# A change to a kernel

A Trainium2 kernel in raw Bass. Each change is traced through the code before it is run; then its result is given, and at the end why.

## The inputs

From the reference program:

~~~python
kernel_name = 'mk_gnn_ffn_d1_gnn_r8_4c4149'
~~~

The reference program's inputs, by name, type and shape:

~~~text
x: float32 [6250, 256]
src: int32 [100000]
dst: int32 [100000]
edge_weight1: float32 [100000, 1]
L0_gnn_mW1: float32 [513, 256]
L0_gnn_mb1: float32 [256]
L0_gnn_ln_g: float32 [256]
L0_gnn_ln_b: float32 [256]
L0_gnn_mW2: float32 [256, 256]
L0_gnn_mb2: float32 [256]
L0_gnn_uW1: float32 [512, 256]
L0_gnn_ub1: float32 [256]
L0_gnn_uW2: float32 [256, 256]
L0_gnn_ub2: float32 [256]
L0_ffn_router_w: float32 [8, 256]
L0_ffn_w1: float32 [8, 256, 256]
L0_ffn_b1: float32 [8, 256]
L0_ffn_w2: float32 [8, 256, 256]
L0_ffn_b2: float32 [8, 256]
~~~

## The kernel

This version passes the check below. Parts that the changes do not touch are left out, as marked.

~~~python
from contextlib import ExitStack
import concourse.bass as bass
from concourse import mybir
F32 = mybir.dt.float32
F32R = mybir.dt.float32r
BF16 = mybir.dt.bfloat16
I32 = mybir.dt.int32
U32 = mybir.dt.uint32
ALU = mybir.AluOpType
ACT = mybir.ActivationFunctionType
AX_X = mybir.AxisListType.X
ds = bass.ds
P = 128
D = 256
KC = D // P
NODES = 6250
EDGES = 100000
EXPERTS = 8
LN_EPS = 1e-5
BIN = P - 2
BINS = -(-NODES // BIN)
# ... lines 22 to 25 left out
RING = 6
GROUPS = -(-(EDGES // GROUP + BINS) // RING) * RING
TILES = 2 * GROUPS
SLOTS = TILES * P
WORDS = 4
# ... lines 31 to 33 left out
NAMES = ["x", "src", "dst", "edge_weight1", "L0_gnn_mW1", "L0_gnn_mb1", "L0_gnn_ln_g", "L0_gnn_ln_b", "L0_gnn_mW2",
         "L0_gnn_mb2", "L0_gnn_uW1", "L0_gnn_ub1", "L0_gnn_uW2", "L0_gnn_ub2", "L0_ffn_router_w", "L0_ffn_w1",
         "L0_ffn_b1", "L0_ffn_w2", "L0_ffn_b2"]
def hold(engine, semaphore, value):
    engine.wait_ge(semaphore, value)
    engine.nop(nofuse=True)
# ... lines 40 to 43 left out
def gnn_ffn(nc, t, out):
    with ExitStack() as whole:
        whole.enter_context(nc.allow_non_contiguous_dma("small transposed parameters"))
        node_rows = whole.enter_context(nc.sbuf_tensor("node_rows", [P, BINS, D], F32))
        dram = {
            "b_rows": nc.dram_tensor("b_rows", (BINS * BIN, D), F32).ap(),
            "u_rows": nc.dram_tensor("u_rows", (BINS * BIN, D), F32).ap(),
            "xh_rows": nc.dram_tensor("xh_rows", (BINS * BIN, D), F32).ap(),
            "sorted_edges": nc.dram_tensor("sorted_edges", (SLOTS, WORDS), F32).ap(),
            "group_bins": nc.dram_tensor("group_bins", (4 * (P - 3),), I32).ap(),
        }
        ident = whole.enter_context(nc.sbuf_tensor("ident", [P, P], F32))
        with ExitStack() as edges:
            kept = {
                "a_at": nc.sbuf_base,
                "a_hi": edges.enter_context(nc.sbuf_tensor("a_hi", [P, BINS, D], F32R)),
                "a_lo": edges.enter_context(nc.sbuf_tensor("a_lo", [P, BINS, D], F32R)),
                "slots": edges.enter_context(nc.sbuf_tensor("slots", [P, TILES, WORDS], F32)),
                "w2_hi": edges.enter_context(nc.sbuf_tensor("w2_hi", [P, KC, D], F32R)),
                "w2_lo": edges.enter_context(nc.sbuf_tensor("w2_lo", [P, KC, D], F32R)),
                "c3": edges.enter_context(nc.sbuf_tensor("c3", [P, D], BF16)),
                "ones3": edges.enter_context(nc.sbuf_tensor("ones3", [P, P], BF16)),
                "iota": edges.enter_context(nc.sbuf_tensor("iota", [P, P], F32)),
            }
            nodes_and_sort(nc, t, dram, node_rows, ident, kept)
            messages(nc, dram, node_rows, ident, kept)
# ... lines 70 to 79 stand in the diff
        def sb(name, shape, dt=F32):
            return ctx.enter_context(nc.sbuf_tensor(name, shape, dt))
        def sem(name):
            return ctx.enter_context(nc.semaphore(name))
        def psum(name):
            return ctx.enter_context(nc.psum_tensor(name, [P, 512], F32))
        pay = sb("pay", [P, EC, WORDS])
        row_of = sb("row_of", [P, EC], I32)
# ... lines 88 to 92 left out
        before = sb("before", [P, P])
# ... lines 94 to 111 left out
        with ExitStack() as early:
            w2 = early.enter_context(nc.sbuf_tensor("w2", [P, KC, D], F32))
        b_out = sb("b_out", [P, 2, D])
        at = [kept["a_at"]]
        def early_sb(name, shape, dt=F32):
            size = 4
            for n in shape[1:]:
                size *= n
            where = at[0]
            at[0] += -(-size // 32) * 32
            return nc.alloc_sbuf_tensor_at(name, shape, dt, offset=where)
# ... lines 123 to 127 left out
        at[0] = kept["a_at"] + 4 * BINS * D
# ... lines 129 to 173 left out
        h_ready = sem("h_ready")
# ... lines 175 to 182 left out
        block = ctx.enter_context(nc.Block())
        n_params = 13
        NQ = P - 3
        STEPS = 5 * BINS + 6
        @block.sync
        def _(sp):
# ... lines 189 to 194 left out
            sp.dma_start(node_rows[0:LAST, BINS - 1, :], t["x"][(BINS - 1) * BIN:, :]).then_inc(x_in, 16)
            sp.wait_ge(cleared, 1)
            sp.dma_start(dram["sorted_edges"].rearrange("(p t) w -> p t w", p=P), slots[:]).then_inc(filled, 16)
            sp.wait_ge(table_ready, 1)
            sp.dma_start(dram["group_bins"].rearrange("(p j) -> p j", p=NQ), gbin_i[0:NQ, :]).then_inc(table_out, 16)
# ... lines 200 to 208 left out
            with sp.Fori(0, BINS // 2) as j:
                for k in range(2):
                    i = 2 * j + k
                    sp.wait_ge(outs_ready, 3 * i + 3)
                    for buf, name in ((b_out, "b_rows"), (u_out, "u_rows"), (xh_out, "xh_rows")):
                        sp.dma_start(dram[name][ds(i * BIN, BIN), :], buf[0:BIN, k, :]).then_inc(outs_stored[k], 16)
            for k in range(2):
                sp.wait_ge(scattered[k], 16 * EC // 2)
            sp.dma_start(slots[:], dram["sorted_edges"].rearrange("(p t) w -> p t w", p=P)).then_inc(sorted_in, 16)
# ... lines 218 to 224 left out
        def _(pool):
            nc.gpsimd.memset(ident[:], 0.0).then_inc(pool_consts, 1)
# ... lines 227 to 238 left out
            def stage_and_scatter(j, k, first):
# ... lines 240 to 242 left out
                nc.gpsimd.tensor_copy(stage_row[0:EP, k, :], row_of[0:EP, ds(s * SC, SC)]).then_inc(staged, 1)
                nc.gpsimd.tensor_copy(stage_pay[0:EP, k], pay[0:EP, ds(s * SC, SC), :]).then_inc(staged, 1)
# ... lines 245 to 264 left out
        def _(act):
            mw1, uw1 = t["L0_gnn_mW1"], t["L0_gnn_uW1"]
            for dst, src in ((w1a, by_chunks(mw1[0:D, :])), (w1b, by_chunks(mw1[D:2 * D, :])),
                             (u1a, by_chunks(uw1[0:D, :])), (w2, by_chunks(t["L0_gnn_mW2"]))):
                act.dma_start(dst[:], src).then_inc(params_in, 16)
            for dst, name in ((b1_all, "L0_gnn_mb1"), (ub1_all, "L0_gnn_ub1"), (ub2_all, "L0_gnn_ub2")):
                act.dma_start(dst[:], one_row(t[name]).broadcast_to([P, D])).then_inc(params_in, 16)
            act.dma_start(wc[:], mw1[2 * D:2 * D + 1, :]).then_inc(params_in, 16)
            act.dma_start(crow[0:1, 0, :], one_row(t["L0_gnn_mb2"])).then_inc(params_in, 16)
            for dst, name in ((gcol, "L0_gnn_ln_g"), (bcol, "L0_gnn_ln_b")):
                for c in range(KC):
                    act.dma_start(dst[:, c:c + 1], t[name][c * P:(c + 1) * P].rearrange("(p o) -> p o", o=1)
                                  ).then_inc(params_in, 16)
            def copies(i, k, first):
                act.wait_ge(h_turned, i + 1)
                if not first:
                    act.wait_ge(node_mul, i - 1)
                nc.scalar.activation(ht[:, k], ps_t[k][:, 0:KC * BIN].rearrange("p (c n) -> p c n", c=KC),
                                     ACT.Copy).then_inc(ht_ready, 1)
                hold(act, node_mul, i + 1)
                nc.scalar.activation(a_hi[0:BIN, ds(i, 1), :], ps_a[0:BIN, 0:D].rearrange("p (o f) -> p o f", o=1),
                                     ACT.Copy).then_inc(a_hi_ready, 1)
            copies(0, 0, True)
            copies(1, 1, True)
            with act.Fori(1, BINS // 2) as j:
                for k in range(2):
                    copies(2 * j + k, k, False)
        @block.tensor
        def _(pe):
# ... lines 294 to 298 left out
            for c in range(KC):
                mm = pe.matmul(ps_c[0:1, 0:D], bcol[:, c:c + 1], w2[:, c, :], start=(c == 0), stop=(c == KC - 1))
            mm.then_inc(c_mul, 1)
            def products(i, k, first):
                pe.wait_ge(h_ready, i + 1)
# ... lines 304 to 311 left out
                for ps, w in ((ps_a, w1a), (ps_b, w1b), (ps_u, u1a)):
                    for c in range(KC):
                        mm = pe.matmul(ps[0:BIN, 0:D], ht[:, k, c, :], w[:, c, :], start=(c == 0),
# ... lines 315 to 482 left out
def messages(nc, dram, node_rows, ident, kept):
    a_hi, a_lo, slots, iota = kept["a_hi"], kept["a_lo"], kept["slots"], kept["iota"]
    w2_hi, w2_lo, c3, ones3 = kept["w2_hi"], kept["w2_lo"], kept["c3"], kept["ones3"]
    with ExitStack() as ctx:
        def sb(name, shape, dt=F32):
            return ctx.enter_context(nc.sbuf_tensor(name, shape, dt))
        def sem(name):
            return ctx.enter_context(nc.semaphore(name))
# ... lines 491 to 494 left out
        rows = [sb(f"rows{r}", [P, 2, D]) for r in range(RING)]
# ... lines 496 to 503 left out
        def psum(name, n=2, width=512):
            return [ctx.enter_context(nc.psum_tensor(f"{name}{k}", [P, width], F32)) for k in range(n)]
# ... lines 506 to 509 left out
        ps_agg = ctx.enter_context(nc.psum_tensor("ps_agg", [P, 512], F32))
# ... lines 511 to 527 left out
        hi_ready = sem("hi_ready")
        lo_ready = sem("lo_ready")
# ... lines 530 to 532 left out
        added = sem("added")
        block = ctx.enter_context(nc.Block())
        def pipeline(engine, step, last):
            for n in range(2 * RING):
                step(n // RING, n % RING, lambda d: n - d >= 0)
            with engine.Fori(2, GROUPS // RING) as j:
                for r in range(RING):
                    step(j, r, lambda d: True)
            for n in range(GROUPS, GROUPS + last):
                step(n // RING, n % RING, lambda d: n - d < GROUPS)
        @block.sync
        def _(sp):
            sp.dma_start(group_bin[:], one_row(dram["group_bins"])).then_inc(table_in, 16)
            sp.wait_ge(table_in, 16)
        @block.gpsimd
        def _(pool):
            nc.gpsimd.memset(half[:], -0.5).then_inc(start, 1)
            pool.wait_ge(start, 1)
            def step(j, r, live):
                n = RING * j + r
                if live(0):
                    if live(RING):
                        hold(pool, rows_turned, n - RING + 1)
                    nc.gpsimd.tensor_copy(dst_row[:, r, :], slots[:, ds(2 * n, 2), 0].bitcast(I32)
                                          ).then_inc(dst_ready, 1)
                    hold(pool, dst_ready, n + 1)
                    for i in range(2):
                        nc.gpsimd.indirect_dma_start(
                            rows[r][:, i, :], None, dram["b_rows"],
                            bass.IndirectOffsetOnAxis(ap=dst_row[:, r, i:i + 1], axis=0)).then_inc(b_landed[r], 16)
                if live(2):
                    g, q = n - 2, (r - 2) % RING
                    hold(pool, stats_ready, g + 1)
                    nc.gpsimd.tensor_scalar(mv[:, q, :, 1], mv[:, q, :, 1], LN_EPS, None, ALU.add
                                            ).then_inc(eps_added, 1)
                    pool.wait_ge(eps_added, g + 1)
                    nc.gpsimd.tensor_tensor(rstd[:, q, :], mv[:, q, :, 1], half[:], ALU.pow).then_inc(rstd_ready, 1)
            pipeline(pool, step, 2)
        @block.scalar
        def _(act):
            def step(j, r, live):
                n = RING * j + r
                if live(3):
                    g, q = n - 3, (r - 3) % RING
                    act.wait_ge(shift_ready, g + 1)
                    for i in range(2):
                        nm = nc.scalar.activation(rows[q][:, i, :], rows[q][:, i, :], ACT.Identity,
                                                  bias=shift[:, q, i:i + 1], scale=rstd[:, q, i:i + 1])
# ... lines 581 to 588 left out
                if live(0):
# ... lines 590 to 593 left out
                    nc.scalar.activation(onehot_t[:, k], ps_oh[:, 0:2 * P].rearrange("p (i n) -> p i n", i=2),
                                         ACT.Copy).then_inc(onehot_t_ready, 1)
                if live(3):
# ... lines 597 to 600 left out
                    nc.scalar.activation(t_hi[:, k].rearrange("p i c e -> p (i c e)"), ps_rt[k][:], ACT.Copy
                                         ).then_inc(hi_ready, 1)
# ... lines 603 to 608 left out
        def _(pe):
            pe.wait_ge(table_in, 16)
            def step(j, r, live):
# ... lines 612 to 614 left out
                if live(1):
# ... lines 616 to 619 left out
                    for i in range(2):
# ... lines 621 to 623 left out
                        mm = pe.matmul(pre, onehot_t[:, k, i, :],
                                       a_lo[:, ds(b, 1), :].rearrange("p o f -> p (o f)"), start=False, stop=True)
                    mm.then_inc(a_gathered, 1)
# ... lines 627 to 633 left out
                if live(3):
                    g, k, q = n - 3, (r - 3) % 2, (r - 3) % RING
                    pe.wait_ge(norm_ready, g + 1)
                    if live(3 + 2):
                        pe.wait_ge(lo_ready, g - 1)
# ... lines 639 to 643 left out
                if live(5):
                    g, k, q = n - 5, (r - 5) % 2, (r - 5) % RING
                    pe.wait_ge(msg_ready, g + 1)
                    if live(5 + 1):
                        pe.wait_ge(added, g + 1)
                    for i in range(2):
                        mm = pe.matmul(ps_agg[0:BIN, 0:D], onehot[:, q, i, 0:BIN], msg[:, k, i, :],
                                       start=(i == 0), stop=(i == 1))
                    mm.then_inc(part_ready, 1)
                if live(4):
                    g, k = n - 4, (r - 4) % 2
                    pe.wait_ge(lo_ready, g + 1)
                    if live(4 + 2):
                        pe.wait_ge(msg_ready, g - 1)
                    for i in range(2):
                        z = ps_z[k][:, i * D:(i + 1) * D]
                        pe.matmul(z, ones3[:], c3[:], start=True, stop=False)
                        for c in range(KC):
                            pe.matmul(z, t_hi[:, k, i, c, :], w2_hi[:, c, :], start=False, stop=False)
                            pe.matmul(z, t_hi[:, k, i, c, :], w2_lo[:, c, :], start=False, stop=False)
                            mm = pe.matmul(z, t_lo[:, k, i, c, :], w2_hi[:, c, :], start=False, stop=(c == KC - 1))
                    mm.then_inc(z_ready, 1)
            pipeline(pe, step, 5)
        @block.vector
        def _(dve):
            nc.vector.memset(node_rows[:], 0.0).then_inc(added, 1)
            dve.wait_ge(table_in, 16)
            def step(j, r, live):
                n = RING * j + r
                if live(6):
                    b = dve.value_load(group_bin[0:1, ds(n - 6, 1)], min_val=0, max_val=BINS - 1)
                if live(3):
                    g, q = n - 3, (r - 3) % RING
                    dve.wait_ge(rstd_ready, g + 1)
                    nc.vector.scalar_tensor_tensor(out=shift[:, q, :], in0=mv[:, q, :, 0], scalar=-1.0,
                                                   in1=rstd[:, q, :], op0=ALU.mult, op1=ALU.mult
                                                   ).then_inc(shift_ready, 1)
                if live(0):
                    if live(RING):
                        dve.wait_ge(part_ready, n - RING + 1)
                    tiles = slots[:, ds(2 * n, 2), :]
# ... lines 685 to 689 left out
                if live(6):
                    g = n - 6
                    dve.wait_ge(part_ready, g + 1)
                    dve.wait_ge(added, g + 1)
                    agg = node_rows[0:BIN, ds(b, 1), :]
                    nc.vector.tensor_tensor(agg, agg, ps_agg[0:BIN, 0:D].rearrange("p (o f) -> p o f", o=1),
                                            ALU.add).then_inc(added, 1)
                if live(2):
                    g, q = n - 2, (r - 2) % RING
                    dve.wait_ge(silu_ready, g + 1)
                    for i in range(2):
                        nc.vector.bn_stats(st6[:, i, :], rows[q][:, i, :]).then_inc(tile_stats, 1)
                if live(4):
                    g, k = n - 4, (r - 4) % 2
                    dve.wait_ge(hi_ready, g + 1)
                    if live(2):
                        dve.wait_ge(tile_stats, 2 * (n - 2) + 2)
                    nc.vector.tensor_tensor(t_lo[:, k].rearrange("p i c e -> p (i c e)"), ps_rt[k][:],
                                            t_hi[:, k].rearrange("p i c e -> p (i c e)").bitcast(F32),
                                            ALU.subtract).then_inc(lo_ready, 1)
# ... lines 710 to 712 left out
                        dve.wait_ge(tile_stats, 2 * g + 2)
                    for i in range(2):
                        ag = nc.vector.bn_aggr(mv[:, q, i, :], st6[:, i, :])
                    ag.then_inc(stats_ready, 1)
                if live(1):
                    g, q = n - 1, (r - 1) % RING
                    dve.wait_ge(a_gathered, g + 1)
                    dve.wait_ge(b_landed[q], 32 * (j + (r >= 1)))
# ... lines 721 to 727 stand in the diff
            return ctx.enter_context(nc.sbuf_tensor(name, shape, dt))
        def sem(name):
            return ctx.enter_context(nc.semaphore(name))
        def psum(name):
            return ctx.enter_context(nc.psum_tensor(name, [P, 512], F32))
        u1b = sb("u1b", [P, KC, D])
        u2 = sb("u2", [P, KC, D])
        rw = sb("rw", [P, KC, EXPERTS])
# ... lines 736 to 748 left out
        ps_at, ps_st, ps_ht = (psum(f"ps_{x}") for x in ("at", "st", "ht"))
        ps_v = [psum("ps_v0"), psum("ps_v1")]
        ps_y = [psum("ps_y0"), psum("ps_y1")]
# ... lines 752 to 762 left out
        y_ready = sem("y_ready")
# ... lines 764 to 775 left out
        block = ctx.enter_context(nc.Block())
        def pipeline(engine, step, last=7):
            for n in range(3 * R):
                step(n // R, n % R, lambda d: n - d >= 0)
            with engine.Fori(3, BINS // R) as j:
                for r in range(R):
                    step(j, r, lambda d: True)
            for n in range(BINS // R * R, BINS + last):
                step(n // R, n % R, lambda d: n - d < BINS)
        def turned_view(ps):
            return ps[:, 0:KC * BIN].rearrange("p (c n) -> p c n", c=KC)
        @block.sync
        def _(sp):
            for dst, src in ((u1b, by_chunks(t["L0_gnn_uW1"][D:2 * D, :])), (u2, by_chunks(t["L0_gnn_uW2"]))):
                sp.dma_start(dst[:], src).then_inc(weights_in, 16)
# ... lines 791 to 796 stand in the diff
                    if live(R):
                        sp.wait_ge(v_added, n - R + 1)
                    sp.dma_start(u_row[0:BIN, r, :], dram["u_rows"][ds(n * BIN, BIN), :]).then_inc(u_in[r], 16)
                    if live(R):
                        sp.wait_ge(x1_ready, n - R + 1)
                    sp.dma_start(xh_row[0:BIN, r, :], dram["xh_rows"][ds(n * BIN, BIN), :]).then_inc(xh_in[r], 16)
            pipeline(sp, step, 0)
        @block.gpsimd
        def _(pool):
            nc.gpsimd.memset(half[:], -0.5).then_inc(half_ready, 1)
            pool.wait_ge(half_ready, 1)
            def step(j, r, live):
                n = R * j + r
                if live(6):
                    g, q = n - 6, (r - 6) % R
                    hold(pool, h2_ready, g + 1)
                    nc.gpsimd.tensor_tensor(node_rows[0:BIN, ds(g, 1), :],
                                            h2[0:BIN, q, :].rearrange("p (o f) -> p o f", o=1),
                                            x1[0:BIN, q, :].rearrange("p (o f) -> p o f", o=1), ALU.add
                                            ).then_inc(sum_ready, 1)
                if live(5):
                    q = (r - 5) % R
                    hold(pool, stats_ready, n - 4)
                    nc.gpsimd.tensor_scalar(mv[0:BIN, q, 1:2], mv[0:BIN, q, 1:2], LN_EPS, None, ALU.add
                                            ).then_inc(eps_added, 1)
                if live(7):
                    g, q = n - 7, (r - 7) % R
                    hold(pool, h2_t_ready, g + 1)
                    nc.gpsimd.tensor_copy(tokens_t[:, :, ds(g * BIN, BIN)], h2_t[:, q]).then_inc(tokens_ready, 1)
                if live(5):
                    q = (r - 5) % R
                    pool.wait_ge(eps_added, n - 4)
                    nc.gpsimd.tensor_tensor(rstd[0:BIN, q, :], mv[0:BIN, q, 1:2], half[0:BIN, :], ALU.pow
                                            ).then_inc(rstd_ready, 1)
            pipeline(pool, step)
        @block.scalar
        def _(act):
            def step(j, r, live):
                n = R * j + r
                if live(4):
                    g, q = n - 4, (r - 4) % R
                    act.wait_ge(act_turned, g + 1)
                    if live(4 + R):
                        act.wait_ge(y_ready, g - R + 1)
                    nc.scalar.activation(act1_t[:, q], turned_view(ps_st), ACT.Copy).then_inc(act_t_ready, 1)
                if live(0):
                    if live(R):
                        hold(act, agg_turned, n - R + 1)
                    nc.scalar.activation(agg[0:BIN, r, :], node_rows[0:BIN, ds(n, 1), :].rearrange("p o f -> p (o f)"),
                                         ACT.Copy).then_inc(agg_ready, 1)
                if live(7):
                    g, q = n - 7, (r - 7) % R
                    act.wait_ge(h2_turned, g + 1)
                    if live(7 + R):
                        act.wait_ge(tokens_ready, g - R + 1)
                        act.wait_ge(l_ready, g - R + 1)
                    nc.scalar.activation(h2_t[:, q], turned_view(ps_ht), ACT.Copy).then_inc(h2_t_ready, 1)
                if live(2):
                    g, q = n - 2, (r - 2) % R
                    act.wait_ge(v_added, g + 1)
                    nc.scalar.activation(act1[0:BIN, q, :], act1[0:BIN, q, :], ACT.Silu).then_inc(silu_ready, 1)
            pipeline(act, step)
        @block.tensor
        def _(pe):
# ... lines 861 to 865 left out
            def product(ps, rows_t, w):
                for c in range(KC):
                    mm = pe.matmul(ps, rows_t[:, c, :], w[:, c, :], start=(c == 0), stop=(c == KC - 1))
                return mm
            def step(j, r, live):
# ... lines 871 to 883 left out
                if live(4):
# ... lines 885 to 888 left out
                    product(ps_y[r % 2][0:BIN, 0:D], act1_t[:, q], u2).then_inc(y_ready, 1)
                if live(7):
                    g, q = n - 7, (r - 7) % R
                    pe.wait_ge(h2_t_ready, g + 1)
                    product(ps_logits[0:BIN, ds(g * EXPERTS, EXPERTS)], h2_t[:, q], rw).then_inc(l_ready, 1)
# ... lines 894 to 904 left out
            pipeline(pe, step)
        @block.vector
        def _(dve):
            def step(j, r, live):
# ... lines 909 to 919 left out
                if live(6):
# ... lines 921 to 925 left out
                    nc.vector.tensor_scalar(h2[0:BIN, q, :], x1[0:BIN, q, :], mv[0:BIN, q, 0:1], rstd[0:BIN, q, :],
                                            ALU.subtract, ALU.mult).then_inc(h2_ready, 1)
# ... lines 928 to 935 left out
                if live(5):
                    g, q = n - 5, (r - 5) % R
                    hold(dve, stats_part, g + 1)
                    nc.vector.bn_aggr(mv[0:BIN, q, :], st6[0:BIN, q, :]).then_inc(stats_ready, 1)
                if live(4):
                    g, q = n - 4, (r - 4) % R
                    dve.wait_ge(y_ready, g + 1)
                    if live(4 + R):
                        dve.wait_ge(sum_ready, g - R + 1)
                    dve.wait_ge(xh_in[q], 16 * j)
# ... lines 946 to 952 stand in the diff
        prob = sb("prob", [P, BINS, EXPERTS])
        index = sb("index", [P, BINS, EXPERTS])
        work = sb("work_r", [P, BINS, EXPERTS])
        hot = [sb("hot0", [P, BINS, EXPERTS]), sb("hot1", [P, BINS, EXPERTS])]
        low = sb("low", [P, BINS])
        best = [sb("best0", [P, BINS]), sb("best1", [P, BINS])]
        first = sb("first", [P, BINS])
        total = sb("total", [P, BINS])
        index_ready = ctx.enter_context(nc.semaphore("index_ready"))
# ... lines 962 to 979 stand in the diff
            def then(ins):
# ... lines 981 to 987 stand in the diff
            dve.wait_ge(exp_ready, 1)
            then(nc.vector.tensor_reduce(low[0:BIN, :], p, AX_X, ALU.add))
            then(nc.vector.reciprocal(total[0:BIN, :], low[0:BIN, :]))
            then(nc.vector.tensor_tensor(p, p, wide(total), ALU.mult))
# ... lines 992 to 1001 stand in the diff
                                                        op1=ALU.add))
                then(nc.vector.tensor_tensor(hot[k][0:BIN], hot[k][0:BIN], wide(best[k]), ALU.mult))
# ... lines 1004 to 1042 stand in the diff
        g_ready = sem("g_ready")
        g_hi_ready = sem("g_hi_ready")
        g_lo_ready = sem("g_lo_ready")
        y_ready = sem("y_ready_e")
# ... lines 1047 to 1184 stand in the diff
    import concourse.bacc as _bacc
    from concourse import mybir as _mybir
    from concourse.bass_utils import run_bass_kernel_spmd as _run
    nc = _bacc.Bacc("TRN2", target_bir_lowering=False, num_devices=1)
    arrays, t = {}, {}
    for name in NAMES:
        a = _np.ascontiguousarray(inputs[name])
        arrays[f"in_{name}"] = a
        t[name] = nc.dram_tensor(f"in_{name}", a.shape, _mybir.dt.from_np(a.dtype), kind="ExternalInput").ap()
    out = nc.dram_tensor("out_rows", _OUT, F32, kind="ExternalOutput").ap()
# ... lines 1195 to 1197 left out
~~~

## The check

Each version is built for the chip and then run in the instruction-level simulator with its race detector on. The run must end, and the outputs must be finite and agree with the reference within bounds. A version can fail by a data race, a semaphore race, a deadlock, NaN or inf, wrong values, a read of memory that it has not written, or a refusal by the build. The simulator fills memory that was never written with NaN and refuses most reads of bytes that still belong to an earlier tile.

## Change 1, to the kernel above

~~~diff
--- before.py
+++ after.py
@@ -70,10 +70,20 @@
         with ExitStack() as rest:
             turned = rest.enter_context(nc.sbuf_tensor("tokens_t", [P, KC, BINS * BIN], F32))
             combine = rest.enter_context(nc.sbuf_tensor("combine", [P, BINS, EXPERTS], F32))
+            w = {"hi": [], "lo": [], "raw": [], "in": rest.enter_context(nc.semaphore("expert_weights_in"))}
+            for m in (1, 2):
+                shape = [P, EXPERTS, KC, D]
+                w["hi"].append(rest.enter_context(nc.sbuf_tensor(f"w{m}_hi_e", shape, F32R)))
+                at = nc.sbuf_base
+                w["lo"].append(rest.enter_context(nc.sbuf_tensor(f"w{m}_lo_e", shape, F32R)))
+                w["raw"].append(nc.alloc_sbuf_tensor_at(f"w{m}_raw", shape, F32, offset=at))
             with nc.psum_tensor("ps_logits", [P, 512], F32) as ps_logits:
-                update(nc, t, dram, node_rows, ident, turned, ps_logits)
-                route(nc, ps_logits, combine)
-            experts(nc, t, node_rows, turned, combine, out)
+                update(nc, t, dram, node_rows, ident, turned, ps_logits, w)
+                w["b1"] = rest.enter_context(nc.sbuf_tensor("b1", [P, KC, EXPERTS], F32))
+                w["b2_rows"] = rest.enter_context(nc.sbuf_tensor("b2_rows", [P, EXPERTS, D], BF16))
+                w["ones3"] = rest.enter_context(nc.sbuf_tensor("ones3_e", [P, P], BF16))
+                route(nc, t, ps_logits, combine, w)
+            experts(nc, node_rows, turned, combine, w, out)
 def nodes_and_sort(nc, t, dram, node_rows, ident, kept):
     a_hi, a_lo, slots = kept["a_hi"], kept["a_lo"], kept["slots"]
     with ExitStack() as ctx:
@@ -721,7 +731,7 @@
                     x = rows[q][:].rearrange("p i f -> p (i f)")
                     nc.vector.tensor_tensor(x, x, ps_pre[q % 2][:], ALU.add).then_inc(pre_ready, 1)
             pipeline(dve, step, 6)
-def update(nc, t, dram, node_rows, ident, tokens_t, ps_logits):
+def update(nc, t, dram, node_rows, ident, tokens_t, ps_logits, w):
     R = 4
     with ExitStack() as ctx:
         def sb(name, shape, dt=F32):
@@ -791,6 +801,8 @@
             for c in range(KC):
                 sp.dma_start(rw[:, c, :], t["L0_ffn_router_w"][:, c * P:(c + 1) * P].rearrange("e p -> p e")
                              ).then_inc(weights_in, 16)
+            for m, name in enumerate(("L0_ffn_w1", "L0_ffn_w2")):
+                sp.dma_start(w["raw"][m][:], t[name].rearrange("e (c p) n -> p e c n", p=P)).then_inc(w["in"], 16)
             def step(j, r, live):
                 n = R * j + r
                 if live(0):
@@ -946,7 +958,7 @@
                     nc.vector.tensor_tensor(x1[0:BIN, q, :], ps_y[r % 2][0:BIN, 0:D], xh_row[0:BIN, q, :], ALU.add
                                             ).then_inc(x1_ready, 1)
             pipeline(dve, step)
-def route(nc, ps_logits, combine):
+def route(nc, t, ps_logits, combine, w):
     with ExitStack() as ctx:
         def sb(name, shape):
             return ctx.enter_context(nc.sbuf_tensor(name, shape, F32))
@@ -962,18 +974,62 @@
         shifted = ctx.enter_context(nc.semaphore("shifted"))
         exp_ready = ctx.enter_context(nc.semaphore("exp_ready"))
         done = ctx.enter_context(nc.semaphore("route_step"))
+        b2 = ctx.enter_context(nc.sbuf_tensor("b2", [EXPERTS, 2, D], F32))
+        b2_part = ctx.enter_context(nc.sbuf_tensor("b2_part", [EXPERTS, 3, D], BF16))
+        b2_dram = nc.dram_tensor("b2_dram", (3, EXPERTS, D), BF16).ap()
+        biases_in = ctx.enter_context(nc.semaphore("biases_in"))
+        b2_step = ctx.enter_context(nc.semaphore("b2_step"))
+        b2_split = ctx.enter_context(nc.semaphore("b2_split"))
+        b2_out = ctx.enter_context(nc.semaphore("b2_out"))
+        b2_in = ctx.enter_context(nc.semaphore("b2_in"))
+        rows_cleared = ctx.enter_context(nc.semaphore("rows_cleared"))
+        hi_ready = ctx.enter_context(nc.semaphore("w_hi_ready"))
+        lo_ready = ctx.enter_context(nc.semaphore("w_lo_ready"))
         block = ctx.enter_context(nc.Block())
         full = [BIN, BINS, EXPERTS]
         def wide(a):
             return a[0:BIN, :].rearrange("p (b o) -> p b o", o=1).broadcast_to(full)
+        @block.sync
+        def _(sp):
+            sp.dma_start(b2[:, 0, :], t["L0_ffn_b2"]).then_inc(biases_in, 16)
+            for c in range(KC):
+                sp.dma_start(w["b1"][:, c, :], t["L0_ffn_b1"][:, c * P:(c + 1) * P].rearrange("e p -> p e")
+                             ).then_inc(biases_in, 16)
+            sp.wait_ge(b2_split, 1)
+            sp.dma_start(b2_dram.rearrange("n e f -> e n f"), b2_part[:]).then_inc(b2_out, 16)
+            sp.wait_ge(b2_out, 16)
+            sp.wait_ge(rows_cleared, 1)
+            sp.dma_start(w["b2_rows"][0:3, :, :], b2_dram).then_inc(b2_in, 16)
+            sp.wait_ge(b2_in, 16)
         @block.gpsimd
         def _(pool):
             nc.gpsimd.iota(index[:], [[0, BINS], [1, EXPERTS]], base=0, channel_multiplier=0,
                            allow_small_or_imprecise_dtypes=True).then_inc(index_ready, 1)
+            nc.gpsimd.memset(w["ones3"][:], 1.0)
+            nc.gpsimd.memset(w["b2_rows"][:], 0.0).then_inc(rows_cleared, 1)
+            pool.wait_ge(biases_in, 16 * (1 + KC))
+            for m in range(3):
+                a, b = b2[:, m % 2, :], b2[:, (m + 1) % 2, :]
+                if m:
+                    pool.wait_ge(b2_step, 2 * m)
+                part = nc.gpsimd.tensor_copy(b2_part[:, m, :], a)
+                if m == 2:
+                    part.then_inc(b2_split, 1)
+                else:
+                    part.then_inc(b2_step, 1)
+                    pool.wait_ge(b2_step, 2 * m + 1)
+                    nc.gpsimd.tensor_tensor(b, a, b2_part[:, m, :], ALU.subtract).then_inc(b2_step, 1)
+            pool.wait_ge(hi_ready, 1)
+            nc.gpsimd.tensor_tensor(w["lo"][0][:], w["raw"][0][:], w["hi"][0][:].bitcast(F32), ALU.subtract
+                                    ).then_inc(lo_ready, 1)
+            pool.wait_ge(lo_ready, 1)
         @block.scalar
         def _(act):
+            act.wait_ge(w["in"], 16 * 2)
+            nc.scalar.activation(w["hi"][0][:], w["raw"][0][:], ACT.Copy).then_inc(hi_ready, 1)
             act.wait_ge(shifted, 1)
             nc.scalar.activation(prob[0:BIN], prob[0:BIN], ACT.Exp).then_inc(exp_ready, 1)
+            nc.scalar.activation(w["hi"][1][:], w["raw"][1][:], ACT.Copy).then_inc(hi_ready, 1)
         @block.vector
         def _(dve):
             steps = [0]
@@ -981,7 +1037,7 @@
                 steps[0] += 1
                 ins.then_inc(done, 1)
                 dve.wait_ge(done, steps[0])
-            c, p, w, idx = combine[0:BIN], prob[0:BIN], work[0:BIN], index[0:BIN]
+            c, p, a, idx = combine[0:BIN], prob[0:BIN], work[0:BIN], index[0:BIN]
             logits = ps_logits[0:BIN, 0:BINS * EXPERTS].rearrange("p (b e) -> p b e", e=EXPERTS)
             then(nc.vector.tensor_reduce(low[0:BIN, :], logits, AX_X, ALU.max))
             nc.vector.tensor_tensor(p, logits, wide(low), ALU.subtract).then_inc(shifted, 1)
@@ -992,10 +1048,10 @@
             dve.wait_ge(index_ready, 1)
             for k in range(2):
                 then(nc.vector.tensor_reduce(best[k][0:BIN, :], p, AX_X, ALU.max))
-                then(nc.vector.tensor_tensor(w, p, wide(best[k]), ALU.is_lt))
-                then(nc.vector.scalar_tensor_tensor(out=w, in0=w, scalar=float(EXPERTS), in1=idx, op0=ALU.mult,
+                then(nc.vector.tensor_tensor(a, p, wide(best[k]), ALU.is_lt))
+                then(nc.vector.scalar_tensor_tensor(out=a, in0=a, scalar=float(EXPERTS), in1=idx, op0=ALU.mult,
                                                     op1=ALU.add))
-                then(nc.vector.tensor_reduce(first[0:BIN, :], w, AX_X, ALU.min))
+                then(nc.vector.tensor_reduce(first[0:BIN, :], a, AX_X, ALU.min))
                 then(nc.vector.tensor_tensor(hot[k][0:BIN], idx, wide(first), ALU.is_equal))
                 if k == 0:
                     then(nc.vector.scalar_tensor_tensor(out=p, in0=hot[0][0:BIN], scalar=-2.0, in1=p, op0=ALU.mult,
@@ -1004,39 +1060,29 @@
             then(nc.vector.tensor_tensor(total[0:BIN, :], best[0][0:BIN, :], best[1][0:BIN, :], ALU.add))
             then(nc.vector.tensor_scalar(total[0:BIN, :], total[0:BIN, :], 1e-12, None, ALU.max))
             then(nc.vector.reciprocal(low[0:BIN, :], total[0:BIN, :]))
-            then(nc.vector.tensor_tensor(w, hot[0][0:BIN], hot[1][0:BIN], ALU.add))
-            then(nc.vector.tensor_tensor(c, w, wide(low), ALU.mult))
-def experts(nc, t, node_rows, tokens_t, combine, out):
+            then(nc.vector.tensor_tensor(a, hot[0][0:BIN], hot[1][0:BIN], ALU.add))
+            then(nc.vector.tensor_tensor(c, a, wide(low), ALU.mult))
+            dve.wait_ge(hi_ready, 2)
+            nc.vector.tensor_tensor(w["lo"][1][:], w["raw"][1][:], w["hi"][1][:].bitcast(F32), ALU.subtract
+                                    ).then_inc(lo_ready, 1)
+def experts(nc, node_rows, tokens_t, combine, w, out):
     PAIR = 2 * BIN
+    E = EXPERTS
+    R = 4
+    PAIRS = BINS // 2
+    w_hi, w_lo, b1, b2_rows, ones3 = w["hi"], w["lo"], w["b1"], w["b2_rows"], w["ones3"]
     with ExitStack() as ctx:
         def sb(name, shape, dt=F32):
             return ctx.enter_context(nc.sbuf_tensor(name, shape, dt))
         def sem(name):
             return ctx.enter_context(nc.semaphore(name))
-        raw = sb("raw", [P, EXPERTS, KC, D])
-        w_hi = [sb(f"w{n}_hi_e", [P, EXPERTS, KC, D], F32R) for n in (1, 2)]
-        w_lo = [sb(f"w{n}_lo_e", [P, EXPERTS, KC, D], F32R) for n in (1, 2)]
-        b1 = sb("b1", [P, KC, EXPERTS])
-        b2 = sb("b2", [EXPERTS, 2, D])
-        b2_part = sb("b2_part", [EXPERTS, 3, D], BF16)
-        b2x = sb("b2x", [P, EXPERTS, D], BF16)
-        ones_e = sb("ones_e", [P, P], BF16)
         tk_hi = sb("tk_hi", [P, KC, PAIR], F32R)
         tk_lo = sb("tk_lo", [P, KC, PAIR], F32R)
-        g = sb("g", [P, 2, KC, PAIR])
-        g_hi = sb("g_hi", [P, 2, KC, PAIR], F32R)
-        g_lo = sb("g_lo", [P, 2, KC, PAIR], F32R)
+        g = sb("g", [P, R, KC, PAIR])
+        g_hi = sb("g_hi", [P, R, KC, PAIR], F32R)
+        g_lo = sb("g_lo", [P, R, KC, PAIR], F32R)
         ps_h = [ctx.enter_context(nc.psum_tensor(f"ps_h{k}", [P, 512], F32)) for k in range(2)]
         ps_y = [ctx.enter_context(nc.psum_tensor(f"ps_ye{k}", [P, 512], F32)) for k in range(2)]
-        b2_dram = nc.dram_tensor("b2_dram", (3, EXPERTS, D), BF16).ap()
-        w_in = [sem("w1_in"), sem("w2_in")]
-        small_in = sem("small_in")
-        w_split = sem("w_split")
-        w_ready = sem("w_ready")
-        b2_step = sem("b2_step")
-        b2_ready = sem("b2_ready")
-        b2_out = sem("b2_out")
-        b2_in = sem("b2_in")
         tk_split = sem("tk_split")
         tk_ready = sem("tk_ready")
         h_ready = sem("h_ready_e")
@@ -1047,138 +1093,111 @@
         added = sem("added_e")
         stored = sem("stored")
         block = ctx.enter_context(nc.Block())
-        CHUNKS = BINS // 2
-        E = EXPERTS
-        def loop(engine, chunk):
-            chunk(0, True)
-            with engine.Fori(1, CHUNKS) as c:
-                chunk(c, False)
+        def pipeline(engine, step, last=0):
+            for e in range(E):
+                step(0, e, lambda d: e - d >= 0, True)
+            with engine.Fori(1, PAIRS - 1) as c:
+                for e in range(E):
+                    step(c, e, lambda d: True, True)
+            for n in range(E * (PAIRS - 1), E * PAIRS + last):
+                step(n // E, n % E, lambda d: n - d < E * PAIRS, False)
         @block.sync
         def _(sp):
-            sp.dma_start(raw[:], t["L0_ffn_w1"].rearrange("e (c p) n -> p e c n", p=P)).then_inc(w_in[0], 16)
-            for c in range(KC):
-                sp.dma_start(b1[:, c, :], t["L0_ffn_b1"][:, c * P:(c + 1) * P].rearrange("e p -> p e")
-                             ).then_inc(small_in, 16)
-            sp.dma_start(b2[:, 0, :], t["L0_ffn_b2"]).then_inc(small_in, 16)
-            sp.wait_ge(w_ready, 1)
-            sp.dma_start(raw[:], t["L0_ffn_w2"].rearrange("e (c p) n -> p e c n", p=P)).then_inc(w_in[1], 16)
-            sp.wait_ge(b2_ready, 1)
-            sp.dma_start(b2_dram.rearrange("n e f -> e n f"), b2_part[:]).then_inc(b2_out, 16)
-            sp.wait_ge(b2_out, 16)
-            sp.dma_start(b2x[0:3, :, :], b2_dram).then_inc(b2_in, 16)
-            with sp.Fori(0, CHUNKS - 1) as c:
+            with sp.Fori(0, PAIRS - 1) as c:
                 sp.wait_ge(added, 2 * E * (c + 1))
                 for i in range(2):
                     sp.dma_start(out[ds((2 * c + i) * BIN, BIN), :],
                                  node_rows[0:BIN, ds(2 * c + i, 1), :].rearrange("p o f -> p (o f)")
                                  ).then_inc(stored, 16)
-            sp.wait_ge(added, 2 * E * CHUNKS)
+            sp.wait_ge(added, 2 * E * PAIRS)
             sp.dma_start(out[(BINS - 2) * BIN:(BINS - 1) * BIN, :], node_rows[0:BIN, BINS - 2, :]).then_inc(stored, 16)
             sp.dma_start(out[(BINS - 1) * BIN:NODES, :], node_rows[0:LAST, BINS - 1, :]).then_inc(stored, 16)
             sp.wait_ge(stored, 16 * BINS)
         @block.scalar
         def _(act):
-            for n in range(2):
-                act.wait_ge(w_in[n], 16)
-                nc.scalar.activation(w_hi[n][:], raw[:], ACT.Copy).then_inc(w_split, 1)
-            act.wait_ge(small_in, 16 * 3)
-            def chunk(c, first):
-                if not first:
-                    hold(act, h_ready, E * c)
-                nc.scalar.activation(tk_hi[:], tokens_t[:, :, ds(c * PAIR, PAIR)], ACT.Copy).then_inc(tk_split, 1)
-                for e in range(E):
-                    k = e % 2
-                    act.wait_ge(h_ready, E * c + e + 1)
-                    if not first or e >= 2:
-                        act.wait_ge(g_lo_ready, E * c + e - 1)
-                    for m in range(KC):
-                        gl = nc.scalar.activation(g[:, k, m, :], ps_h[k][:, m * PAIR:(m + 1) * PAIR], ACT.Gelu,
-                                                  bias=b1[:, m, e:e + 1])
-                    gl.then_inc(g_ready, 1)
-                    act.wait_ge(g_ready, E * c + e + 1)
-                    if not first or e >= 2:
-                        act.wait_ge(y_ready, E * c + e - 1)
-                    nc.scalar.activation(g_hi[:, k], g[:, k], ACT.Copy).then_inc(g_hi_ready, 1)
-            loop(act, chunk)
+            nc.scalar.activation(tk_hi[:], tokens_t[:, :, 0:PAIR], ACT.Copy).then_inc(tk_split, 1)
+            def step(c, e, live, more):
+                n = E * c + e
+                k, r = e % 2, e % R
+                if more and e == E - 1:
+                    hold(act, h_ready, n + 1)
+                    nc.scalar.activation(tk_hi[:], tokens_t[:, :, ds((c + 1) * PAIR, PAIR)], ACT.Copy
+                                         ).then_inc(tk_split, 1)
+                act.wait_ge(h_ready, n + 1)
+                if live(R):
+                    act.wait_ge(g_lo_ready, n - R + 1)
+                for m in range(KC):
+                    gl = nc.scalar.activation(g[:, r, m, :], ps_h[k][:, m * PAIR:(m + 1) * PAIR], ACT.Gelu,
+                                              bias=b1[:, m, e:e + 1])
+                gl.then_inc(g_ready, 1)
+                act.wait_ge(g_ready, n + 1)
+                if live(R):
+                    act.wait_ge(y_ready, n - R + 1)
+                nc.scalar.activation(g_hi[:, r], g[:, r], ACT.Copy).then_inc(g_hi_ready, 1)
+            pipeline(act, step)
         @block.tensor
         def _(pe):
-            pe.wait_ge(w_ready, 2)
-            pe.wait_ge(b2_in, 16)
-            def chunk(c, first):
-                for e in range(E + 1):
-                    if e < E:
-                        k = e % 2
-                        if e == 0:
-                            pe.wait_ge(tk_ready, c + 1)
-                        if not first or e >= 2:
-                            pe.wait_ge(g_ready, E * c + e - 1)
-                        for m in range(KC):
-                            h = ps_h[k][:, m * PAIR:(m + 1) * PAIR]
-                            n = 0
-                            for w, tk in ((w_hi, tk_hi), (w_lo, tk_hi), (w_hi, tk_lo)):
-                                for q in range(KC):
-                                    mm = pe.matmul(h, w[0][:, e, q, m * P:(m + 1) * P], tk[:, q, :], start=(n == 0),
-                                                   stop=(n == 3 * KC - 1))
-                                    n += 1
-                        mm.then_inc(h_ready, 1)
-                    if e > 0:
-                        d, k = e - 1, (e - 1) % 2
-                        pe.wait_ge(g_lo_ready, E * c + d + 1)
-                        if not first or d >= 2:
-                            pe.wait_ge(added, 2 * (E * c + d - 1))
-                        for i in range(2):
-                            y = ps_y[k][0:BIN, i * D:(i + 1) * D]
-                            rows = slice(i * BIN, (i + 1) * BIN)
+            def step(c, e, live, more):
+                n = E * c + e
+                if live(0):
+                    k = e % 2
+                    if e == 0:
+                        pe.wait_ge(tk_ready, c + 1)
+                    if live(2):
+                        pe.wait_ge(g_ready, n - 1)
+                    for m in range(KC):
+                        h = ps_h[k][:, m * PAIR:(m + 1) * PAIR]
+                        i = 0
+                        for a, tk in ((w_hi, tk_hi), (w_lo, tk_hi), (w_hi, tk_lo)):
                             for q in range(KC):
-                                pe.matmul(y, g_hi[:, k, q, rows], w_hi[1][:, d, q, :], start=(q == 0), stop=False)
-                                pe.matmul(y, g_hi[:, k, q, rows], w_lo[1][:, d, q, :], start=False, stop=False)
-                                pe.matmul(y, g_lo[:, k, q, rows], w_hi[1][:, d, q, :], start=False, stop=False)
-                            mm = pe.matmul(y, ones_e[:, 0:BIN], b2x[:, d, :], start=False, stop=True)
-                        mm.then_inc(y_ready, 1)
-            loop(pe, chunk)
+                                mm = pe.matmul(h, a[0][:, e, q, m * P:(m + 1) * P], tk[:, q, :], start=(i == 0),
+                                               stop=(i == 3 * KC - 1))
+                                i += 1
+                    mm.then_inc(h_ready, 1)
+                if live(2):
+                    s, d, k, r = n - 2, (e - 2) % E, e % 2, (e - 2) % R
+                    pe.wait_ge(g_lo_ready, s + 1)
+                    if live(2 + 2):
+                        pe.wait_ge(added, 2 * (s - 1))
+                    for i in range(2):
+                        y = ps_y[k][0:BIN, i * D:(i + 1) * D]
+                        rows = slice(i * BIN, (i + 1) * BIN)
+                        for q in range(KC):
+                            pe.matmul(y, g_hi[:, r, q, rows], w_hi[1][:, d, q, :], start=(q == 0), stop=False)
+                            pe.matmul(y, g_hi[:, r, q, rows], w_lo[1][:, d, q, :], start=False, stop=False)
+                            pe.matmul(y, g_lo[:, r, q, rows], w_hi[1][:, d, q, :], start=False, stop=False)
+                        mm = pe.matmul(y, ones3[:, 0:BIN], b2_rows[:, d, :], start=False, stop=True)
+                    mm.then_inc(y_ready, 1)
+            pipeline(pe, step, 2)
         @block.vector
         def _(dve):
-            nc.vector.memset(ones_e[:], 1.0)
-            nc.vector.memset(b2x[:], 0.0).then_inc(b2_step, 1)
-            for n in range(2):
-                dve.wait_ge(w_split, n + 1)
-                nc.vector.tensor_tensor(w_lo[n][:], raw[:], w_hi[n][:].bitcast(F32), ALU.subtract).then_inc(w_ready, 1)
-                if n == 0:
-                    dve.wait_ge(small_in, 16 * 3)
-                    for m in range(3):
-                        a, b = b2[:, m % 2, :], b2[:, (m + 1) % 2, :]
-                        dve.wait_ge(b2_step, 2 * m + 1)
-                        part = nc.vector.tensor_copy(b2_part[:, m, :], a)
-                        if m == 2:
-                            part.then_inc(b2_ready, 1)
-                        else:
-                            part.then_inc(b2_step, 1)
-                            dve.wait_ge(b2_step, 2 * m + 2)
-                            nc.vector.tensor_tensor(b, a, b2_part[:, m, :], ALU.subtract).then_inc(b2_step, 1)
-            def add(c, d, first):
-                k = d % 2
-                dve.wait_ge(y_ready, E * c + d + 1)
-                for i in range(2):
-                    row = node_rows[0:BIN, ds(2 * c + i, 1), :]
-                    if d:
-                        dve.wait_ge(added, 2 * (E * c + d - 1) + i + 1)
-                    nc.vector.scalar_tensor_tensor(
-                        out=row, in0=ps_y[k][0:BIN, i * D:(i + 1) * D].rearrange("p (o f) -> p o f", o=1),
-                        scalar=combine[0:BIN, ds(2 * c + i, 1), d:d + 1].rearrange("p o e -> p (o e)"), in1=row,
-                        op0=ALU.mult, op1=ALU.add).then_inc(added, 1)
-            def chunk(c, first):
+            def split_tokens(c):
                 dve.wait_ge(tk_split, c + 1)
                 nc.vector.tensor_tensor(tk_lo[:], tokens_t[:, :, ds(c * PAIR, PAIR)], tk_hi[:].bitcast(F32),
                                         ALU.subtract).then_inc(tk_ready, 1)
-                for e in range(E + 1):
-                    if e < E:
-                        k = e % 2
-                        dve.wait_ge(g_hi_ready, E * c + e + 1)
-                        nc.vector.tensor_tensor(g_lo[:, k], g[:, k], g_hi[:, k].bitcast(F32), ALU.subtract
-                                                ).then_inc(g_lo_ready, 1)
-                    if e > 0:
-                        add(c, e - 1, first)
-            loop(dve, chunk)
+            split_tokens(0)
+            def step(c, e, live, more):
+                n = E * c + e
+                if more and e == E - 1:
+                    split_tokens(c + 1)
+                if live(0):
+                    r = e % R
+                    dve.wait_ge(g_hi_ready, n + 1)
+                    nc.vector.tensor_tensor(g_lo[:, r], g[:, r], g_hi[:, r].bitcast(F32), ALU.subtract
+                                            ).then_inc(g_lo_ready, 1)
+                if live(2):
+                    s, d, k = n - 2, (e - 2) % E, e % 2
+                    pair = c if e >= 2 else c - 1
+                    dve.wait_ge(y_ready, s + 1)
+                    for i in range(2):
+                        row = node_rows[0:BIN, ds(2 * pair + i, 1), :]
+                        if d:
+                            dve.wait_ge(added, 2 * (s - 1) + i + 1)
+                        nc.vector.scalar_tensor_tensor(
+                            out=row, in0=ps_y[k][0:BIN, i * D:(i + 1) * D].rearrange("p (o f) -> p o f", o=1),
+                            scalar=combine[0:BIN, ds(2 * pair + i, 1), d:d + 1].rearrange("p o e -> p (o e)"),
+                            in1=row, op0=ALU.mult, op1=ALU.add).then_inc(added, 1)
+            pipeline(dve, step, 2)
 _OUT = (NODES, D)
 def kernel(**inputs):
     import numpy as _np
~~~

### Trace

1. Hunks, in order.
 - Top level: allocates `w1_hi_e`, `w1_lo_e`, `w2_hi_e`, `w2_lo_e` (F32R, 16 KiB a partition each), `raw` at the address of each `lo`, and semaphore `expert_weights_in`; after `update` also `b1`, `b2_rows`, `ones3_e`.
 - `update`: signature, and two sync-queue loads into `raw`.
 - `route`: bias loads, the b2 split on GpSimd, `hi` on ScalarE, `lo[0]` on GpSimd, `lo[1]` on VectorE; semaphores `biases_in`, `b2_step`, `b2_split`, `b2_out`, `b2_in`, `rows_cleared`, `w_hi_ready`, `w_lo_ready`. Local `w` becomes `a`.
 - `experts`: weight preparation removed, `g`, `g_hi`, `g_lo` get R=4 slots, the second product trails by two, and tokens for the next pair are split at e=7.

2. Space during `update`. BINS = 50, BIN = 126. node_rows 51200, ident 512, tokens_t 2·6300·4 = 50400, combine 1600, weights 65536: 169248. u1b, u2, rw add 4160: 173408. Thirteen lines (736–748) are left out. Names used that need a buffer include u_row, xh_row, agg, act1, x1, h2 (4096 each if four slots, 24576) and three transposed buffers (4032 each, 12096): 210080, and the statistics are small. The Trainium skill's SBUF page leaves about 208 KiB, 212992 bytes, usable. The fit is narrow and rests partly on unseen declarations; the printed lines do not show an overflow.

3. Space in `experts`: 169248 + b1 64 + b2_rows 4096 + ones3 256 + tk 4032 + g family 3·8064 = 24192 gives 201888. It fits.

4. The alias. `at = nc.sbuf_base` is read just before `lo` is allocated, and every preceding size is a multiple of 32, so `raw[m]` and `lo[m]` start together. Is anything lost by `lo = raw - hi` in place? Each element is read and then overwritten at its own address, and `hi` is elsewhere. `tensor_tensor` on VectorE has no two-port mode, so no half runs ahead. The alias holds numerically.

5. Who writes `raw` before ScalarE reads it? The loads in `update` increment `w["in"]` by 16 each; ScalarE does `act.wait_ge(w["in"], 16 * 2)`, the full total, so both have landed. The semaphore lives in `rest` and survives the block change. VectorE waits `hi_ready` 2 and GpSimd 1; only ScalarE increments it, in FIFO order, so each count names its instruction.

6. b2 split. biases_in: one load plus KC=2, 48, matches `16 * (1 + KC)`. m=0: copy makes b2_step 1, wait 1, subtract writes `b2[:,1]`, 2. m=1: wait 2, copy 3, wait 3, subtract writes `b2[:,0]`, 4. m=2: wait 4, copy raises b2_split. Every part is complete when sync stores it; sync waits b2_out before reading DRAM back, and rows_cleared before writing rows 0–2. `b2[:,1]` is written before it is read.

7. `w_lo_ready`. GpSimd issues:
 `nc.gpsimd.tensor_tensor(w["lo"][0][:], ...).then_inc(lo_ready, 1)` then `pool.wait_ge(lo_ready, 1)`.
 VectorE ends with
 `nc.vector.tensor_tensor(w["lo"][1][:], ...).then_inc(lo_ready, 1)`.
 Can the wait be met by the wrong one? The semaphore starts at 0, and both increments are 1. GpSimd's waits hi_ready ≥ 1 (and its b2 chain, which depends on bias DMAs). VectorE's waits its routing chain, hi_ready ≥ 2 and `index_ready`. `index_ready` comes from the iota, ahead of everything else on GpSimd. No wait on VectorE follows GpSimd's subtract, and nothing on GpSimd before its wait follows VectorE's subtract. So the two increments are unordered, and value 1 may come from either engine. If VectorE finishes first, the wait passes with `lo[0]` still being written. That wait is therefore ambiguous on any schedule, judged by ordering rather than timing.

8. Does the ambiguity cost data? PE reads `w_lo[0]` only in `experts`, past the block's end. `update` likewise ends with `tokens_ready` and `l_ready` increments whose last values no printed line awaits, though unseen lines might. Whatever the block's end provides, the wait itself remains one that different increments can meet.

9. `experts` pipeline bounds: PAIRS = 25. Prologue c=0, loop c=1..23, tail n=192..199 plus last. tk splits: one initial, then c=0..23 at e=7 make pairs 1..24, total 25; PE waits c+1 up to 25. The tail has `more=False`. n=200, e=0: s=198, d=6, pair 24; n=201: d=7. Correct.

10. Deadlock at e=7, c=0. ScalarE waits h_ready 8. PE h(7) waits g_ready 6, after issuing y(4), which waits g_lo_ready 5 and added 6. VectorE has finished add(4) at most at n=6, needing y(4), which PE issues before h(7). ScalarE then copies tk_hi, VectorE splits, tk_ready 2. PE y(5) needs g_lo 6 and added 8, both earlier on VectorE; h(8) then proceeds. The cycle does not close.

11. Slot reuse. n=4, r=0: gelu waits g_lo_ready 1, g_hi waits y_ready 1; g_lo(4) follows g_hi(4) and hence y(0). ps_h: h(8) waits g_ready 7, the reader g(6). ps_y: y(s) waits 2(s−1) adds, which covers s−2. tk_hi overwrite waits all eight h of its pair. Middle trip c=10, e=1: s=79, d=7, pair=9, wait added 2·78+i+1, the preceding expert on that row. These close.

12. Output stores wait 16(c+1) adds, i.e. all eight experts of pair c, from one engine; the stored total is 48 + 2 = 50 transfers. Closed.

13. Weighing: arithmetic, slots and pipeline order hold on the printed lines. The space sum is narrow with hidden lines. The one definite defect is `pool.wait_ge(lo_ready, 1)` against two unordered incrementing engines, and it is independent of timing. The forecast is a semaphore race on `w_lo_ready` in `route`.

Verdict before the run: it fails with a semaphore race (chance of passing: 14 in 100).

### Result

The version failed with a semaphore race.

~~~text
SemaphoreRace: DVE (I-5581) increments semaphore 210:w_lo_ready from 1 to 2 and is not ordered after Pool (I-5583)'s wait for it >= 1, which can be met by Pool (I-5522) (incremented it to 1) and also by this update: on hardware the wait may pass after either.
~~~

## Trying a fix

Step 7 found this fault: I-5522 is GpSimd's `lo[0]` subtract, I-5583 its wait for 1, I-5581 VectorE's unordered `lo[1]` increment of `w_lo_ready`. The repair must leave one incrementing engine; `then` moves VectorE's onto `done`, already its own, keeping GpSimd's wait.

~~~diff
--- before.py
+++ after.py
@@ -1064,6 +1064,5 @@
             then(nc.vector.tensor_tensor(c, a, wide(low), ALU.mult))
             dve.wait_ge(hi_ready, 2)
-            nc.vector.tensor_tensor(w["lo"][1][:], w["raw"][1][:], w["hi"][1][:].bitcast(F32), ALU.subtract
-                                    ).then_inc(lo_ready, 1)
+            then(nc.vector.tensor_tensor(w["lo"][1][:], w["raw"][1][:], w["hi"][1][:].bitcast(F32), ALU.subtract))
 def experts(nc, node_rows, tokens_t, combine, w, out):
     PAIR = 2 * BIN
~~~

Only GpSimd's subtract now raises `w_lo_ready`, so the wait for 1 names it. `then` counts VectorE's subtract on `done`, which only VectorE raises and awaits, so no cycle over engines appears. `w_hi_ready` rises only from ScalarE, in order, and the DMA waits take full totals. No space or semaphore is added. The remaining risk is a second fault in `experts`, hidden so far, though its printed counts close. Chance of passing: 87 in 100.

The patched version passed the check.

The run confirms that the ambiguous count is gone and that no second fault hid behind it in the simulator; the patched version was not run on a chip. The patch cures the fault at the price of one VectorE wait on its own last subtract in `route`. "The repair must leave one incrementing engine" is too strong: a wait for the total of 2 would also name both increments.

## Why change 1 failed

For a wait for at least a count, an increment that it did not count is safe when ordered after the wait, or after the increments that the wait counted; VectorE's was ordered after neither. The rule comes from the race check. Before the change both `lo` subtracts ran on VectorE, in order, on `w_ready`, and the matmuls waited for its total with `pe.wait_ge(w_ready, 2)`. On a chip (not run) an early pass matters only if the block's end does not complete Pool's subtract.

The trace in hindsight. Step 7 decided it, and it holds, as does the in-order reading of `hi_ready` in step 5. Step 2's 210080 bytes rests on left-out declarations and assumed slot counts; the build got as far as the race check, so the space doubt is settled for `update`. The patched version's pass bears out, for the simulator, the pipeline and slot steps 9 to 12 and the in-place `lo` of step 4, though step 4 argues from VectorE while `lo[0]` is subtracted on GpSimd. Step 8's question about what the block's end provides stays open for a chip: in the patched version each engine waits for its own `lo` subtract inside `route`, but the matmuls in `experts` still wait on neither count.

To carry over. When a change splits work over two engines and lets both increment one semaphore by 1 each, check each wait below the total: unless the increment that it does not count is ordered after that wait, or after the increments that it counts, the count does not say whose work is done.
